# A change to a kernel

A Trainium2 kernel in raw Bass. Each change is traced through the code before it is run; then its result is given, and at the end why.

## The inputs

From the reference program:

~~~python
kernel_name = 'mk_decoder_postln_d2_seqx_r8_98fb0b'
~~~

The reference program's inputs, by name, type and shape:

~~~text
x: float32 [8, 128, 512]
ctx_4096: float32 [8, 128, 512]
mask_1x1xSxS2_ff0: float32 [1, 1, 128, 128]
L0_attn_w_down: float32 [128, 512]
L0_attn_b_down: float32 [128]
L0_attn_w_up: float32 [512, 128]
L0_attn_b_up: float32 [512]
L0_attn_gate1: float32 []
L0_attn_hy_in_w: float32 [552, 128]
L0_attn_hy_conv_w: float32 [288, 1, 7]
L0_attn_hy_conv_b: float32 [288]
L0_attn_hy_dt_bias: float32 [4]
L0_attn_hy_A_log: float32 [4]
L0_attn_hy_D: float32 [4]
L0_attn_hy_fcD_w: float32 [4, 256]
L0_attn_hy_norm_w: float32 [256]
L0_attn_hy_out_w: float32 [128, 256]
L0_xattn_Wq: float32 [1536, 512]
L0_xattn_Wk: float32 [384, 512]
L0_xattn_Wv: float32 [384, 512]
L0_xattn_Wo: float32 [512, 1536]
L0_ffn_gate_w: int32 [512, 1792]
L0_ffn_gate_z: int32 [4, 1792]
L0_ffn_gate_s: float32 [4, 1792]
L0_ffn_up_w: int32 [512, 1792]
L0_ffn_up_z: int32 [4, 1792]
L0_ffn_up_s: float32 [4, 1792]
L0_ffn_down_w: int32 [1792, 512]
L0_ffn_down_z: int32 [14, 512]
L0_ffn_down_s: float32 [14, 512]
L1_attn_w_qkv: float32 [1536, 512]
L1_attn_b_qkv: float32 [1536]
L1_attn_w_out: float32 [512, 512]
L1_attn_b_out: float32 [512]
L1_xattn_Wq: float32 [4096, 512]
L1_xattn_Wk: float32 [1024, 512]
L1_xattn_Wv: float32 [1024, 512]
L1_xattn_Wo: float32 [512, 4096]
L1_xattn_q_norm_w: float32 [128]
L1_xattn_k_norm_w: float32 [128]
L1_ffn_W: float32 [512, 512]
L1_ffn_b: float32 [512]
L1_ffn_A: float32 [8, 16, 512]
L1_ffn_B: float32 [8, 512, 16]
L1_ffn_router_W: float32 [8, 512]
L1_ffn_router_b: float32 [8]
~~~

## The kernel

This version passes the check below. Parts that the changes do not touch are left out, as marked.

~~~python
import math
from contextlib import ExitStack
import numpy as np
import concourse.bass as bass
from concourse import mybir
from concourse.alu_op_type import AluOpType as ALU
FP32 = mybir.dt.float32
F32R = mybir.dt.float32r
INT32 = mybir.dt.int32
ACT = mybir.ActivationFunctionType
AX = mybir.AxisListType.X
P = 128
B, S, D = 8, 128, 512
KC = D // P
TOK = B * S
HALF = 512
LN_EPS = 1e-5
def bc(ap, axis, shape):
    return ap.unsqueeze(axis).to_broadcast(shape)
# ... lines 20 to 23 left out
        self.xtok = sb("xtok", [P, B, D])
# ... lines 25 to 28 left out
        self.ident, self.ones = sb("ident", [P, P]), sb("ones", [P, P])
        self.minus_half = sb("minus_half", [P, 32])
# ... lines 31 to 33 left out
class Chain:
    def __init__(self, eng, sem, per=0, turn=0):
        self.eng, self.sem, self.base, self.n, self.per = eng, sem, turn * per, 0, per
    def step(self, ins):
        self.n += 1
        ins.then_inc(self.sem, 1)
        self.eng.wait_ge(self.sem, self.base + self.n)
    def end(self):
        assert self.n == self.per, (self.n, self.per)
# ... lines 43 to 67 left out
def norm_gpsimd(pool, m, s):
    pool.wait_ge(s["var"], 1)
    pool.tensor_tensor(m.rstd[:, :], m.var[:, :], m.minus_half[:, 0:B], ALU.pow).then_inc(s["rstd"], 1)
def norm_tensor(pe, m, s):
    for b in range(B):
        pe.wait_ge(s["x"], b + 1)
        if b >= 2:
            pe.wait_ge(s["lo"], b - 1)
        for c in range(KC):
            last = pe.transpose(m.norm_bank[b % 2][:, c * P:(c + 1) * P], m.xtok[:, b, c * P:(c + 1) * P], m.ident[:, :])
        last.then_inc(s["turned"], 1)
def norm_scalar(act, m, s):
    for b in range(B):
        act.wait_ge(s["turned"], b + 1)
        act.activation(m.xT_hi[:, :, b * P:(b + 1) * P], m.norm_bank[b % 2][:, :].rearrange("p (c n) -> p c n", c=KC),
                       ACT.Copy).then_inc(s["hi"], 1)
DM, DIN, DST, NH, HDIM, TAPS = 128, 256, 16, 4, 64, 7
CONV = DIN + 2 * DST
ZDT = DIN + 2 * NH
L = B
DIST = L - 1
LAYERS = 2
EXP_FLOOR = -200.0
A_LOG_CEIL = 84.0
def hydra_stage(nc, m, io, sem):
    with ExitStack() as ctx:
        def sb(name, shape, dt=FP32):
# ... lines 95 to 100 stand in the diff
        w_zdt = sb("w_zdt", [P, ZDT])
        w_xbc = sb("w_xbc", [P, CONV])
        taps = sb("taps", [P, TAPS, CONV])
        w_conv = sb("w_conv", [P, TAPS, CONV])
        conv_b = sb("conv_b", [P, CONV])
        dt_bias = sb("dt_bias", [P, NH])
        a_log = sb("a_log", [P, NH])
        d_skip = sb("d_skip", [P, NH])
        fcd = sb("fcd", [P, 2, NH])
        norm_w = sb("norm_w", [P, 2])
        w_out = sb("w_out", [P, 2, DM])
        w_up = sb("w_up", [P, D])
        b_up = sb("b_up", [P, D])
        gate = sb("gate", [P, 1])
# ... lines 115 to 120 stand in the diff
        dt_raw = sb("dt_raw", [P, L, 2, NH])
        dt = sb("dt", [P, 2, L, NH])
        sp = [sb(f"sp{i}", [P, L * 2 * NH]) for i in range(6)]
        neg_a = sb("neg_a", [P, NH])
        cb_prod = sb("cb_prod", [P, L, L, DST])
        cb = sb("cb", [P, L * L + L + 1])
# ... lines 127 to 155 stand in the diff
                sp_.dma_start(m.xtok[:, :, :], io["x"].rearrange("b s d -> s b d")).then_inc(ld["up"], 16)
                sp_.dma_start(w_up[:, :], io["w_upT"]).then_inc(ld["up"], 16)
                sp_.dma_start(b_up[:, :], io["b_up"].partition_broadcast(P)).then_inc(ld["up"], 16)
                sp_.wait_ge(s["mid"], 2)
                sp_.dma_start(xT0, io["ctxT"].rearrange("(c p) n -> p c n", p=P)).then_inc(ld["ctx"], 16)
                sp_.wait_ge(s["c_lo"], KC)
                for n, w in enumerate(("wk0", "wv0")):
                    width = KC * io[w].shape[1]
                    sp_.dma_start(m.pre[:, n * width:(n + 1) * width].rearrange("p (c n) -> p c n", c=KC),
                                  io[w].rearrange("(c p) n -> p c n", p=P)).then_inc(ld["kv"], 16)
# ... lines 166 to 171 stand in the diff
                pool.dma_start(a_log[:, :], io["a_log"].partition_broadcast(P)).then_inc(ld["small"], 16)
                pool.dma_start(d_skip[:, :], io["d_skip"].partition_broadcast(P)).then_inc(ld["small"], 16)
                pool.dma_start(gate[:, :], io["gate1"].partition_broadcast(P)).then_inc(ld["small"], 16)
                for c in range(2):
                    pool.dma_start(norm_w[:, c:c + 1], io["norm_w"][c * P:(c + 1) * P].rearrange("(p a) -> p a", a=1)).then_inc(ld["small"], 16)
                pool.dma_start(fcd[:, :, :], io["fcD_wT"].rearrange("(c p) n -> p c n", p=P)).then_inc(ld["small"], 16)
                pool.dma_start(w_out[:, :, :], io["out_wT"].rearrange("(c p) n -> p c n", p=P)).then_inc(ld["small"], 16)
                pool.memset(m.ident[:, :], 0.0).then_inc(s["ident"], 1)
                pool.wait_ge(s["ident"], 1)
                pool.affine_select(out=m.ident[:, :], in_=m.ident[:, :], compare_op=ALU.not_equal, fill=1.0, base=0,
                                   pattern=[[-1, P]], channel_multiplier=1).then_inc(s["ident"], 1)
                pool.memset(m.minus_half[:, :], -0.5).then_inc(s["consts"], 1)
                pool.memset(m.ones[:, :], 1.0).then_inc(s["consts"], 1)
                pool.wait_ge(ld["conv"], 16)
                pool.wait_ge(ld["in"], 48)
                pool.tensor_tensor(w_conv[:, :, :], taps[:, :, :], bc(w_xbc[:, :], 1, [P, TAPS, CONV]), ALU.mult).then_inc(s["wconv"], 1)
                pool.wait_ge(s["consts"], 2)
                pool.wait_ge(ld["ctx"], 16)
                for c in range(KC):
# ... lines 191 to 331 stand in the diff
                    ch.step(dve.tensor_tensor(z[:, :], z[:, :], e[:, :], ALU.mult))
                    ch.step(dve.tensor_tensor(z2[:, :], z[:, :], z[:, :], ALU.mult))
                    ch.step(dve.tensor_scalar(q[:, :], z2[:, :], 1.0 / 15, None, ALU.mult))
                    for n in (13, 11, 9, 7, 5, 3):
                        ch.step(dve.scalar_tensor_tensor(q[:, :], q[:, :], 1.0 / n, z2[:, :], ALU.add, ALU.mult))
                    ch.step(dve.scalar_tensor_tensor(q[:, :], q[:, :], 1.0, z[:, :], ALU.add, ALU.mult))
# ... lines 338 to 401 stand in the diff
    FEATS = G * HD
    KEYS = 2 * P
    UNITS = Q * B
    CTX_ITEMS = B + 2 * BLOCKS
    FILLS = UNITS
    PIECES_Q, PIECES_O = KC, BLOCKS
    STEPS = UNITS + 4
    with ExitStack() as ctx:
        def sb(name, shape, dt=FP32):
            return ctx.enter_context(nc.sbuf_tensor("xa0_" + name, shape, dt))
        def pb(name, n=HALF):
            return ctx.enter_context(nc.psum_tensor("xa0_" + name, [P, n], FP32))
        SLOT = KC * FEATS
        raw_k, raw_v = (m.pre[:, n * SLOT:(n + 1) * SLOT].rearrange("p (c n) -> p c n", c=KC) for n in range(2))
        raw_q = raw_k
        raw_o = m.pre[:, SLOT:2 * SLOT].rearrange("p (j n) -> p j n", j=BLOCKS)
        wide_hi, wide_lo = (sb(n, [P, 2, SLOT], F32R) for n in ("wide_hi", "wide_lo"))
        k_hi, k_lo, v_hi, v_lo = (w[:, n, :].rearrange("p (c n) -> p c n", c=KC) for n in range(2) for w in (wide_hi, wide_lo))
        q0_hi, q0_lo = (sb(n, [P, SLOT], F32R) for n in ("q_hi", "q_lo"))
        spare_hi, spare_lo = (x[:, 0:3, :].rearrange("p c n -> p (c n)") for x in (m.cT_hi, m.cT_lo))
        out_hi, out_lo = (x[:, 2 * TOK:2 * TOK + 2 * BLOCKS * P].rearrange("p (a n) -> p a n", a=2) for x in (spare_hi, spare_lo))
        kT = sb("kT", [P, BLOCKS, B, KEYS])
        v = sb("v", [P, B, 2, FEATS])
        qT = sb("qT", [P, 2, BLOCKS, 2 * P])
        prob = sb("prob", [P, 3, Q, KEYS])
        prT = sb("prT", [P, 2 * Q, P])
        peak, total, inv = (sb(n, [P, 3, Q]) for n in ("peak", "total", "inv"))
        score = pb("score", 4 * HALF)
# ... lines 430 to 443 left out
        def mixed(w, c):
# ... lines 445 to 451 left out
        with nc.Block() as block_:
            @block_.sync
            def _(sp):
                src = io["wq0"].rearrange("(c p) (g i n) -> p c g i n", p=P, g=G, i=Q)
# ... lines 456 to 521 left out
            def _(pe):
                def keys(out, x_hi, x_lo, j, h):
                    cols = slice(h * HALF, (h + 1) * HALF)
# ... lines 525 to 527 left out
                def values_of(out, x_hi, x_lo, b):
                    cols = slice(b * P, (b + 1) * P)
# ... lines 530 to 532 left out
                def queries(f, out):
                    p = f // 2
                    i, cols = p // 4, slice(p % 4 * 2 * P, (p % 4 + 1) * 2 * P)
# ... lines 536 to 607 left out
                def out_rows(u):
                    i = u // B
                    pe.wait_ge(s["out_lo"], u + 1)
                    pe.wait_ge(s["q"], min(u + 6, FILLS))
                    if u % B == 0:
                        pe.wait_ge(s["split_o"], PIECES_O * (i + 1))
                    if u:
                        pe.wait_ge(s["add"], u)
                    hi, lo = wo(i)
                    for j in range(BLOCKS):
                        cols = slice(j * P, (j + 1) * P)
                        last = three(pe, rows[:, :], out_hi[:, u % 2, cols], out_lo[:, u % 2, cols], hi[:, j, :], lo[:, j, :],
                                     j == 0, j == BLOCKS - 1)
                    last.then_inc(s["rows"], 1)
# ... lines 622 to 646 left out
            def _(act):
# ... lines 648 to 683 left out
                for t in range(STEPS):
# ... lines 685 to 693 left out
                    if t < UNITS:
# ... lines 695 to 697 left out
                        for r in range(G):
                            last = act.activation(prob[:, t % 3, r, :], score4[:, r, 0:KEYS], ACT.Exp, bias=peak[:, t % 3, r:r + 1],
                                                  accum_out=total[:, t % 3, r:r + 1])
# ... lines 701 to 735 left out
                        dve.tensor_tensor(m.xtok[:, b, :], m.xtok[:, b, :], rows[:, :], ALU.add).then_inc(s["add"], 1)
# ... lines 737 to 753 left out
def cross1_stage(nc, m, io, sem):
    G, HD, Q = 8, 128, 4
# ... lines 756 to 759 left out
    with ExitStack() as ctx:
        def sb(name, shape, dt=FP32):
            return ctx.enter_context(nc.sbuf_tensor("xa1_" + name, shape, dt))
        def pb(name):
            return ctx.enter_context(nc.psum_tensor("xa1_" + name, [P, HALF], FP32))
# ... lines 765 to 769 left out
        ssq, ms, rs = (sb(n, [P, Q + 1]) for n in ("ssq", "ms", "rs"))
# ... lines 771 to 777 left out
        qp, kvp, qt, kt, score, turn, mixed, rows = (pb(n) for n in ("qp", "kvp", "qt", "kt", "score", "turn", "mixed", "rows"))
# ... lines 779 to 783 left out
        with nc.Block() as block:
# ... lines 785 to 861 left out
            def _(pe):
                def project_kv(u):
                    g, b = u // B, u % B
                    cols = slice(b * P, (b + 1) * P)
# ... lines 866 to 876 left out
                def project_q(u):
                    g, b = u // B, u % B
                    cols = slice(b * P, (b + 1) * P)
# ... lines 880 to 921 left out
                def out_rows(u):
                    g = u // B
                    pe.wait_ge(s["out_lo"], u + 1)
                    if u % B == 0:
                        pe.wait_ge(s["split_o"], PIECES_O * (g + 1))
                    if u:
                        pe.wait_ge(s["add"], u)
                    for h in range(Q):
                        last = three(pe, rows[:, :], out_hi[:, u % 2, h, :], out_lo[:, u % 2, h, :],
                                     o_hi[:, g % 2, h, :], o_lo[:, g % 2, h, :], h == 0, h == Q - 1)
                    last.then_inc(s["rows"], 1)
# ... lines 933 to 968 left out
            def _(act):
# ... lines 970 to 975 left out
                for t in range(STEPS):
# ... lines 977 to 1013 left out
                    if 0 <= u < UNITS:
                        act.wait_ge(s["peak"], u + 1)
                        for h in range(Q):
                            last = act.activation(prob[:, u % 2, h, :], prob[:, u % 2, h, :], ACT.Exp, bias=peak[:, u % 2, h:h + 1],
                                                  accum_out=total[:, u % 2, h:h + 1])
# ... lines 1019 to 1044 left out
                        dve.tensor_tensor(m.xtok[:, b, :], m.xtok[:, b, :], rows[:, :], ALU.add).then_inc(s["add"], 1)
# ... lines 1046 to 1065 left out
                        dve.tensor_reduce(ssq[:, 0:Q], qn[:, :, :], AX, ALU.add).then_inc(s["ssq"], 1)
# ... lines 1067 to 1101 left out
MT = 2
TURNS = INNER // (MT * P)
WIDE = MT * P
TILES = INNER // P
def ffn_stage_inputs(sp, io, dest_q, dest_z, g, done):
    cols = slice(g * WIDE, (g + 1) * WIDE)
# ... lines 1108 to 1115 left out
def ffn0_stage(nc, m, io, sem):
    UNITS = 4 * TURNS
    RING = 6
    LAST = TURNS - 1
    with ExitStack() as ctx:
        def sb(name, shape, dt=FP32):
            return ctx.enter_context(nc.sbuf_tensor("ff_" + name, shape, dt))
        def pb(name):
            return ctx.enter_context(nc.psum_tensor("ff_" + name, [P, HALF], FP32))
# ... lines 1125 to 1139 left out
        mid, end, drain = {}, {}, []
# ... lines 1141 to 1214 left out
                def out_rows(g, b):
                    r = B * g + b
                    half = b // 4
                    pe.wait_ge(s["dn_lo"], MT * (g + 1))
                    pe.wait_ge(s["h_lo"], 4 * g + 2 * (half + 1))
                    if r >= 2:
                        pe.wait_ge(s["add"], r - 1)
                    for k in range(MT):
                        last = three(pe, rows[r % 2][:, :], h_hi[:, g % 2, k, b * P:(b + 1) * P], h_lo[:, g % 2, k, b * P:(b + 1) * P],
                                     dn_hi[:, g % 2, k, :], dn_lo[:, g % 2, k, :], k == 0, k == MT - 1)
                    last.then_inc(s["rows"], 1)
# ... lines 1226 to 1307 left out
                    dve.tensor_tensor(m.xtok[:, b, :], m.xtok[:, b, :], rows[r % 2][:, :], ALU.add).then_inc(s["add"], 1)
# ... lines 1309 to 1351 left out
AC = AH // HC
# ... lines 1353 to 1368 left out
        last = pe.transpose(bank[:, c * P:(c + 1) * P], m.xtok[:, b, c * P:(c + 1) * P], m.ident[:, :])
# ... lines 1370 to 1377 left out
def self_stage(nc, m, io, sem):
    UNITS = B * AC
    PAIR = 2 * P
    ROW = 32
    PADDED = AH * ROW
    STEPS = 4 * (B - 1) + 12
    SMALL = 3 * AC + 2
    with ExitStack() as ctx:
        def sb(name, shape, dt=FP32):
            return ctx.enter_context(nc.sbuf_tensor("sa_" + name, shape, dt))
        def pb(name, n=HALF):
            return ctx.enter_context(nc.psum_tensor("sa_" + name, [P, n], FP32))
# ... lines 1390 to 1395 left out
        KEYS = AC * 2 * PAIR
        kv = sb("kv", [P, 2, KEYS + 2 * PADDED])
# ... lines 1398 to 1405 left out
        bias = sb("bias", [P, 3, AC])
# ... lines 1407 to 1480 left out
                        pool.tensor_tensor(m.cT_lo[:, k, :], raw_c[:, k, :], raw(m.cT_hi[:, k, :]), ALU.subtract).then_inc(s["c_lo"], 1)
# ... lines 1482 to 1517 left out
                def out_rows(b):
                    pe.wait_ge(s["oT_lo"], AC * (b + 1))
                    pe.wait_ge(s["o_lo"], 1)
                    for c in range(AC):
                        last = three(pe, proj[:, :], oT_hi[:, b % 2, c, :], oT_lo[:, b % 2, c, :], wo_hi[:, c, :], wo_lo[:, c, :],
                                     c == 0, c == AC - 1)
                    last.then_inc(s["rows"], 1)
# ... lines 1525 to 1658 left out
                        dve.tensor_tensor(m.xtok[:, b, :], m.xtok[:, b, :], proj[:, :], ALU.add).then_inc(s["add"], 1)
# ... lines 1660 to 1687 left out
                        dve.tensor_copy(m.cT_hi[:, k, :], raw_c[:, k, :]).then_inc(s["c_hi"], 1)
# ... lines 1689 to 1692 left out
def lora_stage(nc, m, io, sem):
    with ExitStack() as ctx:
        def sb(name, shape, dt=FP32):
            return ctx.enter_context(nc.sbuf_tensor("lo_" + name, shape, dt))
        def pb(name):
            return ctx.enter_context(nc.psum_tensor("lo_" + name, [P, HALF], FP32))
# ... lines 1699 to 1701 left out
        bias = sb("bias", [P, D])
# ... lines 1703 to 1712 left out
        small = pb("small")
# ... lines 1714 to 1797 left out
                    dve.tensor_tensor(m.xtok[:, b, :], m.xtok[:, b, :], rows[b % 2][:, :], ALU.add).then_inc(s["add"], 1)
# ... lines 1799 to 1802 left out
def program(nc, io):
    with ExitStack() as ctx:
        def sb(name, shape, dt=FP32):
            return ctx.enter_context(nc.sbuf_tensor(name, shape, dt))
        m = Memory(sb)
        early = ctx.enter_context(ExitStack())
        m.pre = early.enter_context(nc.sbuf_tensor("pre", [P, KC * TOK], FP32))
# ... lines 1810 to 1814 left out
            def sem(name):
                used.append(nc.alloc_semaphore(name))
                return used[-1]
# ... lines 1818 to 1825 left out
    bias = slopes[:, None] * np.arange(1 - S, 1, dtype=np.float32)[None, :]
# ... lines 1827 to 1852 left out
    arrays, io = {}, {}
# ... lines 1854 to 1856 left out
        io[name] = tensor
# ... lines 1858 to 1861 left out
~~~

## The check

Each version is built for the chip and then run in the instruction-level simulator with its race detector on. The run must end, and the outputs must be finite and agree with the reference within bounds. A version can fail by a data race, a semaphore race, a deadlock, NaN or inf, wrong values, a read of memory that it has not written, or a refusal by the build. The simulator fills memory that was never written with NaN and refuses most reads of bytes that still belong to an earlier tile.

## Change 1, to the kernel above

~~~diff
--- before.py
+++ after.py
@@ -95,6 +95,7 @@
             return ctx.enter_context(nc.sbuf_tensor("hy_" + name, shape, dt))
         def pb(name, n=HALF):
             return ctx.enter_context(nc.psum_tensor("hy_" + name, [P, n], FP32))
+        PRODS, GATED = 3, 4
         xT0 = m.pre[:, :].rearrange("p (c n) -> p c n", c=KC)
         w_down = sb("w_down", [P, KC, DM])
         b_down = sb("b_down", [P, 1])
@@ -115,6 +116,7 @@
         mix = sb("mix", [P, 2])
         x_mid = sb("x_mid", [P, TOK])
         uT = sb("uT", [P, TOK])
+        u_tok = sb("u_tok", [P, 2, DM])
         z_act = sb("z_act", [P, L, DIN])
         xbc = sb("xbc", [P, L, CONV])
         xsT = sb("xsT", [P, 2, TOK])
@@ -127,29 +129,32 @@
         seg = sb("seg", [P, 2, DIST, L, NH])
         dec = sb("dec", [P, 2, DIST, L, NH])
         mixw = sb("mixw", [P, (L * L + L + 1) * NH])
-        prod = [sb(f"prod{i}", [P, L, DIN]) for i in range(2)]
-        yz = sb("yz", [P, L, DIN])
+        prod = [sb(f"prod{i}", [P, L, DIN]) for i in range(PRODS)]
+        yz = sb("yz", [P, GATED, DIN])
         junk = sb("junk", [P, DIN])
         ssq = sb("ssq", [P, L])
         msq = sb("msq", [P, L])
         rms = sb("rms", [P, L])
-        yT = sb("yT", [P, 2, TOK])
+        yT = sb("yT", [P, 2, 2, P])
         hm = sb("hm", [P, TOK])
         bank = [pb(f"bank{i}") for i in range(6)]
         skip_bank = pb("skip_bank", L * NH)
-        ld = {n: sem("hy_ld_" + n) for n in ("x", "gelu", "in", "conv", "small", "up", "ctx", "kv")}
+        ld = {n: sem("hy_ld_" + n) for n in ("x0", "x1", "gelu", "in", "conv", "small", "up", "ctx", "kv")}
         s = {n: sem("hy_" + n) for n in (
-            "ident", "consts", "mid", "mid_act", "u", "wconv", "alpha", "alpha_exp", "a_exp", "na", "z_mm",
+            "ident", "consts", "mid", "mid_act", "wconv", "w_out", "alpha", "alpha_exp", "a_exp", "na", "z_mm",
             "z_out", "c_mm", "c_out", "xbc", "xs_tr", "xs_T", "skip", "chain", "pool", "sp_in", "sp_exp",
-            "seg", "dec", "w_ok", "prod", "y_mm", "yz", "ssq", "msq", "rms", "yn", "y_tr", "y_T", "o_mm",
-            "mixed", "up_mm", "xres", "resid", "c_hi", "c_lo")}
+            "seg", "dec", "prod", "half", "y_mm", "yz", "ssq", "msq", "rms", "y_tr", "y_T", "o_mm", "o_out",
+            "u_tr", "u", "mixed", "up_mm", "xres", "resid", "c_hi", "c_lo")}
+        def token(t):
+            return slice(t * P, (t + 1) * P)
         with nc.Block() as block:
             @block.sync
             def _(sp_):
-                for c in range(KC):
-                    sp_.dma_start(xT0[:, c, :], io["xT"].rearrange("(c p) n -> p c n", p=P)[:, c, :]).then_inc(ld["x"], 16)
                 sp_.dma_start(w_down[:, :, :], io["w_downT"].rearrange("(c p) n -> p c n", p=P)).then_inc(ld["gelu"], 16)
                 sp_.dma_start(b_down[:, :], io["b_down"].rearrange("(p a) -> p a", a=1)).then_inc(ld["gelu"], 16)
+                for h in range(2):
+                    cols = slice(h * HALF, (h + 1) * HALF)
+                    sp_.dma_start(xT0[:, :, cols], io["xT"].rearrange("(c p) n -> p c n", p=P)[:, :, cols]).then_inc(ld[f"x{h}"], 16)
                 sp_.dma_start(w_zdt[:, 0:DIN], io["in_wT"][:, 0:DIN]).then_inc(ld["in"], 16)
                 sp_.dma_start(w_zdt[:, DIN:ZDT], io["in_wT"][:, DIN + CONV:DIN + CONV + 2 * NH]).then_inc(ld["in"], 16)
                 sp_.dma_start(w_xbc[:, :], io["in_wT"][:, DIN:DIN + CONV]).then_inc(ld["in"], 16)
@@ -166,6 +171,13 @@
                 sp_.wait_ge(ld["kv"], 32)
             @block.gpsimd
             def _(pool):
+                def halves(n, t):
+                    pool.wait_ge(s["prod"], n + 1)
+                    x = prod[n % PRODS]
+                    pool.tensor_tensor(x[:, 0:L // 2, :], x[:, 0:L // 2, :], x[:, L // 2:L, :], ALU.add).then_inc(s["half"], 1)
+                def root(n, t):
+                    pool.wait_ge(s["msq"], n + 1)
+                    pool.tensor_tensor(rms[:, t:t + 1], msq[:, t:t + 1], m.minus_half[:, 0:1], ALU.pow).then_inc(s["rms"], 1)
                 pool.dma_start(taps[:, :, :], io["conv_w"].partition_broadcast(P)).then_inc(ld["conv"], 16)
                 pool.dma_start(conv_b[:, :], io["conv_b"].partition_broadcast(P)).then_inc(ld["small"], 16)
                 pool.dma_start(dt_bias[:, :], io["dt_bias"].partition_broadcast(P)).then_inc(ld["small"], 16)
@@ -191,141 +203,188 @@
                     pool.tensor_tensor(m.cT_hi[:, c:c + 1, :], xT0[:, c:c + 1, :], bc(m.ones[:, 0:1], 2, [P, 1, TOK]), ALU.mult).then_inc(s["c_hi"], 1)
                     pool.wait_ge(s["c_hi"], c + 1)
                     pool.tensor_tensor(m.cT_lo[:, c, :], xT0[:, c, :], raw(m.cT_hi[:, c, :]), ALU.subtract).then_inc(s["c_lo"], 1)
-                with pool.Fori(0, LAYERS) as i:
-                    pool.wait_ge(s["msq"], i + 1)
-                    pool.tensor_tensor(rms[:, :], msq[:, :], m.minus_half[:, 0:L], ALU.pow).then_inc(s["rms"], 1)
+                for i in range(LAYERS):
+                    for t in range(L + 3):
+                        if t < L:
+                            halves(L * i + t, t)
+                        if t >= 3:
+                            root(L * i + t - 3, t - 3)
             @block.tensor
             def _(pe):
-                pe.wait_ge(ld["x"], 16 * KC)
+                def z_and_dt(i, t):
+                    u = uT if i else x_mid
+                    if i:
+                        pe.wait_ge(s["u"], L * i - 1 if t == 0 else L * i)
+                    else:
+                        pe.wait_ge(s["mid_act"], t // 4 + 1)
+                    if t >= 2:
+                        pe.wait_ge(s["z_out"], L * i + t - 1)
+                    pe.matmul(bank[t % 2][:, 0:ZDT], u[:, token(t)], w_zdt[:, :], start=True, stop=True).then_inc(s["z_mm"], 1)
+                def conv(i, t):
+                    u = uT if i else x_mid
+                    if t >= 4:
+                        pe.wait_ge(s["c_out"], L * i + t - 3)
+                    first = max(0, TAPS - 1 - t)
+                    for k in range(first, TAPS):
+                        last = pe.matmul(bank[2 + t % 4][:, 0:CONV], u[:, token(t - (TAPS - 1) + k)], w_conv[:, k, :],
+                                         start=k == first, stop=k == TAPS - 1)
+                    last.then_inc(s["c_mm"], 1)
+                def turn_xs(i, t):
+                    n = L * i + t
+                    pe.wait_ge(s["xbc"], n + 1)
+                    pe.wait_ge(s["z_out"], L * i + L)
+                    if t >= 2:
+                        pe.wait_ge(s["xs_T"], n - 1)
+                    for c in range(2):
+                        last = pe.transpose(bank[t % 2][:, c * P:(c + 1) * P], xbc[:, t, c * P:(c + 1) * P], m.ident[:, :])
+                    last.then_inc(s["xs_tr"], 1)
+                def skip(i, t):
+                    pe.wait_ge(s["xs_T"], L * i + t + 1)
+                    for c in range(2):
+                        last = pe.matmul(skip_bank[:, t * NH:(t + 1) * NH], xsT[:, c, token(t)], fcd[:, c, :], start=c == 0, stop=c == 1)
+                    last.then_inc(s["skip"], 1)
+                def mixed_sum(i, t):
+                    n = L * i + t
+                    pe.wait_ge(s["half"], n + 1)
+                    if t >= 2:
+                        pe.wait_ge(s["yz"], n - 1)
+                    for src in range(L // 2):
+                        last = pe.matmul(bank[2 + t % 2][:, 0:DIN], m.ident[:, :], prod[n % PRODS][:, src, :], start=src == 0, stop=src == L // 2 - 1)
+                    last.then_inc(s["y_mm"], 1)
+                def turn_y(i, t):
+                    n = L * i + t
+                    pe.wait_ge(s["yz"], n + 1)
+                    if t >= 2:
+                        pe.wait_ge(s["y_T"], n - 1)
+                    for c in range(2):
+                        last = pe.transpose(bank[4 + t % 2][:, c * P:(c + 1) * P], yz[:, t % GATED, c * P:(c + 1) * P], m.ident[:, :])
+                    last.then_inc(s["y_tr"], 1)
+                def project_out(i, t):
+                    n = L * i + t
+                    pe.wait_ge(s["y_T"], n + 1)
+                    if t >= 2:
+                        pe.wait_ge(s["u"], n - 1)
+                    for c in range(2):
+                        last = pe.matmul(bank[t % 2][:, 0:DM], yT[:, t % 2, c, :], w_out[:, c, :], start=c == 0, stop=c == 1)
+                    last.then_inc(s["o_mm"], 1)
+                def turn_u(i, t):
+                    n = L * i + t
+                    pe.wait_ge(s["o_out"], n + 1)
+                    pe.transpose(bank[t % 2][:, DM:2 * DM], u_tok[:, t % 2, :], m.ident[:, :]).then_inc(s["u_tr"], 1)
                 pe.wait_ge(ld["gelu"], 32)
                 for h in range(2):
+                    pe.wait_ge(ld[f"x{h}"], 16)
                     for c in range(KC):
                         last = pe.matmul(bank[h][:, :], w_down[:, c, :], xT0[:, c, h * HALF:(h + 1) * HALF],
                                          start=c == 0, stop=c == KC - 1)
                     last.then_inc(s["mid"], 1)
-                pe.wait_ge(s["wconv"], 1)
+                pe.wait_ge(ld["in"], 48)
                 pe.wait_ge(s["ident"], 2)
-                pe.wait_ge(ld["small"], 16 * 9)
-                with pe.Fori(0, LAYERS) as i:
-                    pe.wait_ge(s["u"], 2 * i + 2)
+                for i in range(LAYERS):
                     for t in range(L):
+                        z_and_dt(i, t)
+                    if i == 0:
+                        pe.wait_ge(s["wconv"], 1)
+                        pe.wait_ge(s["w_out"], 2)
+                    for t in range(L):
+                        conv(i, t)
                         if t >= 2:
-                            pe.wait_ge(s["z_out"], L * i + t - 1)
-                        pe.matmul(bank[t % 2][:, 0:ZDT], uT[:, t * P:(t + 1) * P], w_zdt[:, :],
-                                  start=True, stop=True).then_inc(s["z_mm"], 1)
-                        if t >= 2:
-                            pe.wait_ge(s["c_out"], L * i + t - 1)
-                        first = max(0, TAPS - 1 - t)
-                        for k in range(first, TAPS):
-                            src = t - (TAPS - 1) + k
-                            last = pe.matmul(bank[2 + t % 2][:, 0:CONV], uT[:, src * P:(src + 1) * P], w_conv[:, k, :],
-                                             start=k == first, stop=k == TAPS - 1)
-                        last.then_inc(s["c_mm"], 1)
-                    for t in range(L):
-                        pe.wait_ge(s["xbc"], L * i + t + 1)
-                        if t >= 2:
-                            pe.wait_ge(s["xs_T"], L * i + t - 1)
-                        for c in range(2):
-                            last = pe.transpose(bank[4 + t % 2][:, c * P:(c + 1) * P], xbc[:, t, c * P:(c + 1) * P], m.ident[:, :])
-                        last.then_inc(s["xs_tr"], 1)
-                    for t in range(L):
-                        pe.wait_ge(s["xs_T"], L * i + t + 1)
-                        for c in range(2):
-                            last = pe.matmul(skip_bank[:, t * NH:(t + 1) * NH], xsT[:, c, t * P:(t + 1) * P], fcd[:, c, :],
-                                             start=c == 0, stop=c == 1)
-                    last.then_inc(s["skip"], 1)
-                    for t in range(L):
-                        pe.wait_ge(s["prod"], L * i + t + 1)
-                        if t >= 2:
-                            pe.wait_ge(s["yz"], L * i + t - 1)
-                        for src in range(L):
-                            last = pe.matmul(bank[t % 2][:, 0:DIN], m.ident[:, :], prod[t % 2][:, src, :],
-                                             start=src == 0, stop=src == L - 1)
-                        last.then_inc(s["y_mm"], 1)
-                    for t in range(L):
-                        pe.wait_ge(s["yn"], L * i + t + 1)
-                        if t >= 2:
-                            pe.wait_ge(s["y_T"], 2 * (L * i + t - 1))
-                        for c in range(2):
-                            last = pe.transpose(bank[2 + t % 2][:, c * P:(c + 1) * P], yz[:, t, c * P:(c + 1) * P], m.ident[:, :])
-                        last.then_inc(s["y_tr"], 1)
-                    for h in range(2):
-                        pe.wait_ge(s["y_T"], 2 * (L * i + L))
-                        for c in range(2):
-                            last = pe.matmul(bank[4 + h][:, :], w_out[:, c, :], yT[:, c, h * HALF:(h + 1) * HALF],
-                                             start=c == 0, stop=c == 1)
-                        last.then_inc(s["o_mm"], 1)
+                            turn_xs(i, t - 2)
+                        if t >= 4:
+                            skip(i, t - 4)
+                    for t in range(L - 2, L):
+                        turn_xs(i, t)
+                    for t in range(L - 4, L):
+                        skip(i, t)
+                    for t in range(L + 4):
+                        if t < L:
+                            mixed_sum(i, t)
+                        if 2 <= t < L + 2:
+                            turn_y(i, t - 2)
+                        if 3 <= t < L + 3:
+                            project_out(i, t - 3)
+                        if t >= 4:
+                            turn_u(i, t - 4)
                 pe.wait_ge(ld["up"], 48)
                 for b in range(B):
                     pe.wait_ge(s["mixed"], b // 4 + 1)
                     if b >= 2:
                         pe.wait_ge(s["resid"], b - 1)
-                    pe.matmul(bank[b % 2][:, :], hm[:, b * P:(b + 1) * P], w_up[:, :], start=True, stop=True).then_inc(s["up_mm"], 1)
+                    pe.matmul(bank[2 + b % 2][:, :], hm[:, token(b)], w_up[:, :], start=True, stop=True).then_inc(s["up_mm"], 1)
             @block.scalar
             def _(act):
+                def silu_xbc(i, t):
+                    act.wait_ge(s["c_out"], L * i + t + 1)
+                    act.activation(xbc[:, t, :], xbc[:, t, :], ACT.Silu).then_inc(s["xbc"], 1)
+                def out_xsT(i, t):
+                    act.wait_ge(s["xs_tr"], L * i + t + 1)
+                    act.activation(xsT[:, :, token(t)], bank[t % 2][:, 0:DIN].rearrange("p (c n) -> p c n", c=2), ACT.Copy).then_inc(s["xs_T"], 1)
+                def square(i, t):
+                    n = L * i + t
+                    act.wait_ge(s["yz"], n + 1)
+                    if n:
+                        act.wait_ge(s["ssq"], n)
+                    act.activation(junk[:, :], yz[:, t % GATED, :], ACT.Square, accum_out=ssq[:, t:t + 1]).then_inc(s["ssq"], 1)
+                def out_yT(i, t):
+                    act.wait_ge(s["y_tr"], L * i + t + 1)
+                    if L * i + t >= 2:
+                        act.wait_ge(s["o_mm"], L * i + t - 1)
+                    act.activation(yT[:, t % 2, :, :], bank[4 + t % 2][:, 0:DIN].rearrange("p (c n) -> p c n", c=2), ACT.Copy).then_inc(s["y_T"], 1)
+                def out_rows(i, t):
+                    n = L * i + t
+                    act.wait_ge(s["o_mm"], n + 1)
+                    act.wait_ge(s["rms"], n + 1)
+                    if n >= 2:
+                        act.wait_ge(s["u_tr"], n - 1)
+                    act.activation(u_tok[:, t % 2, :], bank[t % 2][:, 0:DM], ACT.Copy, scale=rms[:, t:t + 1]).then_inc(s["o_out"], 1)
+                def out_uT(i, t):
+                    act.wait_ge(s["u_tr"], L * i + t + 1)
+                    act.activation(uT[:, token(t)], bank[t % 2][:, DM:2 * DM], ACT.Copy).then_inc(s["u"], 1)
                 for h in range(2):
                     act.wait_ge(s["mid"], h + 1)
                     act.activation(x_mid[:, h * HALF:(h + 1) * HALF], bank[h][:, :], ACT.Gelu, bias=b_down[:, :]).then_inc(s["mid_act"], 1)
-                for h in range(2):
-                    act.wait_ge(s["mid_act"], h + 1)
-                    act.activation(uT[:, h * HALF:(h + 1) * HALF], x_mid[:, h * HALF:(h + 1) * HALF], ACT.Copy).then_inc(s["u"], 1)
                 act.wait_ge(ld["small"], 16 * 9)
                 act.activation(sp[0][:, 0:1], gate[:, :], ACT.Exp, scale=-1.0).then_inc(s["alpha_exp"], 1)
                 act.wait_ge(s["na"], 1)
                 act.activation(neg_a[:, :], a_log[:, :], ACT.Exp).then_inc(s["a_exp"], 1)
-                with act.Fori(0, LAYERS) as i:
+                for i in range(LAYERS):
                     for t in range(L):
                         act.wait_ge(s["z_mm"], L * i + t + 1)
                         act.activation(z_act[:, t, :], bank[t % 2][:, 0:DIN], ACT.Silu)
                         act.activation(dt_raw[:, t, :, :].rearrange("p a h -> p (a h)"), bank[t % 2][:, DIN:ZDT], ACT.Copy).then_inc(s["z_out"], 1)
-                        act.wait_ge(s["c_out"], L * i + t + 1)
-                        act.activation(xbc[:, t, :], xbc[:, t, :], ACT.Silu).then_inc(s["xbc"], 1)
                     act.wait_ge(s["sp_in"], i + 1)
                     act.activation(sp[1][:, :], sp[0][:, :], ACT.Exp).then_inc(s["sp_exp"], 1)
                     for t in range(L):
-                        act.wait_ge(s["xs_tr"], L * i + t + 1)
-                        act.activation(xsT[:, :, t * P:(t + 1) * P], bank[4 + t % 2][:, 0:DIN].rearrange("p (c n) -> p c n", c=2),
-                                       ACT.Copy).then_inc(s["xs_T"], 1)
-                    act.wait_ge(s["seg"], i + 1)
-                    act.activation(dec[:, :, :, :, :], dec[:, :, :, :, :], ACT.Exp).then_inc(s["dec"], 1)
-                    for t in range(L):
-                        act.wait_ge(s["yz"], L * i + t + 1)
-                        if t:
-                            act.wait_ge(s["ssq"], L * i + t)
-                        act.activation(junk[:, :], yz[:, t, :], ACT.Square, accum_out=ssq[:, t:t + 1]).then_inc(s["ssq"], 1)
-                    for t in range(L):
-                        act.wait_ge(s["y_tr"], L * i + t + 1)
-                        for c in range(2):
-                            act.activation(yT[:, c, t * P:(t + 1) * P], bank[2 + t % 2][:, c * P:(c + 1) * P], ACT.Copy,
-                                           scale=norm_w[:, c:c + 1]).then_inc(s["y_T"], 1)
-                    for h in range(2):
-                        act.wait_ge(s["o_mm"], 2 * i + h + 1)
-                        act.activation(uT[:, h * HALF:(h + 1) * HALF], bank[4 + h][:, :], ACT.Copy).then_inc(s["u"], 1)
+                        silu_xbc(i, t)
+                        if t == 5:
+                            act.wait_ge(s["seg"], i + 1)
+                            act.activation(dec[:, :, :, :, :], dec[:, :, :, :, :], ACT.Exp).then_inc(s["dec"], 1)
+                        if t >= 2:
+                            out_xsT(i, t - 2)
+                    for t in range(L - 2, L):
+                        out_xsT(i, t)
+                    for t in range(2, L + 4):
+                        if t < L + 2:
+                            square(i, t - 2)
+                            out_yT(i, t - 2)
+                        if 3 <= t < L + 3:
+                            out_rows(i, t - 3)
+                        if t >= 4:
+                            out_uT(i, t - 4)
             @block.vector
             def _(dve):
-                dve.memset(seg[:, :, :, :, :], 0.0).then_inc(s["pool"], 1)
-                dve.wait_ge(ld["small"], 16 * 9)
-                dve.tensor_scalar(a_log[:, :], a_log[:, :], A_LOG_CEIL, None, ALU.min).then_inc(s["na"], 1)
-                dve.wait_ge(s["alpha_exp"], 1)
-                pre = Chain(dve, s["alpha"])
-                pre.step(dve.tensor_scalar(sp[2][:, 0:1], sp[0][:, 0:1], 1.0, None, ALU.add))
-                pre.step(dve.reciprocal(sp[3][:, 0:1], sp[2][:, 0:1]))
-                pre.step(dve.tensor_scalar(mix[:, 0:1], sp[3][:, 0:1], 1.0, None, ALU.add))
-                pre.step(dve.tensor_scalar(mix[:, 1:2], sp[3][:, 0:1], -1.0, 1.0, ALU.mult, ALU.add))
-                dve.wait_ge(s["a_exp"], 1)
-                pre.step(dve.tensor_scalar(neg_a[:, :], neg_a[:, :], -1.0, None, ALU.mult))
-                dve.wait_ge(s["pool"], 1)
-                with dve.Fori(0, LAYERS) as i:
-                    ch = Chain(dve, s["chain"], 47, i)
-                    for t in range(L):
-                        dve.wait_ge(s["c_mm"], L * i + t + 1)
-                        dve.tensor_tensor(xbc[:, t, :], bank[2 + t % 2][:, 0:CONV], conv_b[:, :], ALU.add).then_inc(s["c_out"], 1)
+                ch = Chain(dve, s["chain"])
+                v, e, z, z2, q = sp[2], sp[1], sp[3], sp[4], sp[5]
+                def conv_bias(i, t):
+                    dve.wait_ge(s["c_mm"], L * i + t + 1)
+                    dve.tensor_tensor(xbc[:, t, :], bank[2 + t % 4][:, 0:CONV], conv_b[:, :], ALU.add).then_inc(s["c_out"], 1)
+                def softplus_in(i):
                     dve.wait_ge(s["z_out"], L * i + L)
-                    v, e, z, z2, q = sp[2], sp[1], sp[3], sp[4], sp[5]
                     ch.step(dve.tensor_tensor(v[:, :].rearrange("p (a t h) -> p a t h", a=2, h=NH),
                                               dt_raw[:, :, :, :].rearrange("p t a h -> p a t h"),
                                               dt_bias[:, :].unsqueeze(1).unsqueeze(1).to_broadcast([P, 2, L, NH]), ALU.add))
                     dve.scalar_tensor_tensor(sp[0][:, :], v[:, :], -1.0, v[:, :], ALU.mult, ALU.min).then_inc(s["sp_in"], 1)
+                def softplus_out(i):
                     dve.wait_ge(s["sp_exp"], i + 1)
                     ch.step(dve.tensor_scalar(q[:, :], e[:, :], 2.0, None, ALU.add))
                     ch.step(dve.reciprocal(z[:, :], q[:, :]))
@@ -338,64 +397,110 @@
                     ch.step(dve.tensor_scalar(v[:, :], v[:, :], 0.0, None, ALU.max))
                     ch.step(dve.scalar_tensor_tensor(dt[:, :, :, :].rearrange("p a t h -> p (a t h)"), q[:, :], 2.0, v[:, :],
                                                      ALU.mult, ALU.add))
+                def distances():
                     for d in range(1, DIST):
                         n = DIST - d
                         dve.tensor_tensor(seg[:, 0, d, 0:n, :], seg[:, 0, d - 1, 0:n, :], dt[:, 0, d:d + n, :], ALU.add).then_inc(s["chain"], 1)
                         ch.n += 1
                         ch.step(dve.tensor_tensor(seg[:, 1, d, d + 1:L, :], seg[:, 1, d - 1, d + 1:L, :], dt[:, 1, 1:1 + n, :], ALU.add))
+                def exponents():
                     ch.step(dve.tensor_tensor(dec[:, :, :, :, :].rearrange("p a d s h -> p (a d s) h"),
                                               seg[:, :, :, :, :].rearrange("p a d s h -> p (a d s) h"),
                                               bc(neg_a[:, :], 1, [P, 2 * DIST * L, NH]), ALU.mult))
                     dve.tensor_scalar(dec[:, :, :, :, :], dec[:, :, :, :, :], EXP_FLOOR, None, ALU.max).then_inc(s["seg"], 1)
+                def decays(i):
+                    dve.wait_ge(s["dec"], i + 1)
+                    for a in range(2):
+                        ch.step(dve.tensor_tensor(dec[:, a, :, :, :], dec[:, a, :, :, :], bc(dt[:, a, :, :], 1, [P, DIST, L, NH]), ALU.mult))
+                def diag(t0, s0, n):
+                    o = (L * t0 + s0) * NH
+                    return mixw[:, o:o + n * (L + 1) * NH].rearrange("p (n k) -> p n k", k=(L + 1) * NH)[:, :, 0:NH]
+                def cdiag(t0, s0, n):
+                    o = L * t0 + s0
+                    return cb[:, o:o + n * (L + 1)].rearrange("p (n k) -> p n k", k=L + 1)[:, :, 0:1].to_broadcast([P, n, NH])
+                def mixing_weights(i):
                     dve.wait_ge(s["xbc"], L * i + L)
                     ch.step(dve.tensor_tensor(cb_prod[:, :, :, :], bc(xbc[:, :, DIN + DST:CONV], 2, [P, L, L, DST]),
                                               bc(xbc[:, :, DIN:DIN + DST], 1, [P, L, L, DST]), ALU.mult))
                     ch.step(dve.tensor_reduce(cb[:, 0:L * L], cb_prod[:, :, :, :].rearrange("p t s n -> p (t s) n"), AX, ALU.add))
-                    dve.wait_ge(s["dec"], i + 1)
-                    for a in range(2):
-                        ch.step(dve.tensor_tensor(dec[:, a, :, :, :], dec[:, a, :, :, :], bc(dt[:, a, :, :], 1, [P, DIST, L, NH]), ALU.mult))
-                    def diag(t0, s0, n):
-                        o = (L * t0 + s0) * NH
-                        return mixw[:, o:o + n * (L + 1) * NH].rearrange("p (n k) -> p n k", k=(L + 1) * NH)[:, :, 0:NH]
-                    def cdiag(t0, s0, n):
-                        o = L * t0 + s0
-                        return cb[:, o:o + n * (L + 1)].rearrange("p (n k) -> p n k", k=L + 1)[:, :, 0:1].to_broadcast([P, n, NH])
                     for d in range(DIST):
                         n = DIST - d
                         dve.tensor_tensor(diag(d + 1, 0, n), cdiag(d, 0, n), dec[:, 0, d, 0:n, :], ALU.mult).then_inc(s["chain"], 1)
                         dve.tensor_tensor(diag(0, d + 1, n), cdiag(1, d + 1, n), dec[:, 1, d, d + 1:L, :], ALU.mult).then_inc(s["chain"], 1)
                         ch.n += 2
-                    dve.wait_ge(s["skip"], i + 1)
+                    dve.wait_ge(s["skip"], L * i + L)
                     ch.step(dve.tensor_tensor(diag(0, 0, L), skip_bank[:, :].rearrange("p (t h) -> p t h", h=NH),
                                               bc(d_skip[:, :], 1, [P, L, NH]), ALU.add))
-                    ch.end()
-                    for t in range(L + 1):
+                def products(i, t):
+                    n = L * i + t
+                    if n >= PRODS:
+                        dve.wait_ge(s["y_mm"], n - PRODS + 1)
+                    dve.tensor_tensor(prod[n % PRODS][:, :, :].rearrange("p s (h n) -> p s h n", h=NH),
+                                      xbc[:, :, 0:DIN].rearrange("p s (h n) -> p s h n", h=NH),
+                                      bc(mixw[:, t * L * NH:(t + 1) * L * NH].rearrange("p (s h) -> p s h", h=NH), 3,
+                                         [P, L, NH, HDIM]), ALU.mult).then_inc(s["prod"], 1)
+                def gated(i, t):
+                    n = L * i + t
+                    dve.wait_ge(s["y_mm"], n + 1)
+                    if n >= GATED:
+                        dve.wait_ge(s["y_tr"], n - GATED + 1)
+                        dve.wait_ge(s["ssq"], n - GATED + 1)
+                    dve.tensor_tensor(yz[:, t % GATED, :], bank[2 + t % 2][:, 0:DIN], z_act[:, t, :], ALU.mult).then_inc(s["yz"], 1)
+                def mean_square(i, t):
+                    dve.wait_ge(s["ssq"], L * i + t + 1)
+                    dve.tensor_scalar(msq[:, t:t + 1], ssq[:, t:t + 1], 1.0 / DIN, 1e-5, ALU.mult, ALU.add).then_inc(s["msq"], 1)
+                dve.memset(seg[:, :, :, :, :], 0.0).then_inc(s["pool"], 1)
+                dve.wait_ge(ld["small"], 16 * 9)
+                dve.tensor_scalar(a_log[:, :], a_log[:, :], A_LOG_CEIL, None, ALU.min).then_inc(s["na"], 1)
+                for c in range(2):
+                    dve.tensor_scalar(w_out[:, c, :], w_out[:, c, :], norm_w[:, c:c + 1], None, ALU.mult).then_inc(s["w_out"], 1)
+                dve.wait_ge(s["alpha_exp"], 1)
+                pre = Chain(dve, s["alpha"])
+                pre.step(dve.tensor_scalar(sp[2][:, 0:1], sp[0][:, 0:1], 1.0, None, ALU.add))
+                pre.step(dve.reciprocal(sp[3][:, 0:1], sp[2][:, 0:1]))
+                pre.step(dve.tensor_scalar(mix[:, 0:1], sp[3][:, 0:1], 1.0, None, ALU.add))
+                pre.step(dve.tensor_scalar(mix[:, 1:2], sp[3][:, 0:1], -1.0, 1.0, ALU.mult, ALU.add))
+                dve.wait_ge(s["a_exp"], 1)
+                pre.step(dve.tensor_scalar(neg_a[:, :], neg_a[:, :], -1.0, None, ALU.mult))
+                dve.wait_ge(s["pool"], 1)
+                for i in range(LAYERS):
+                    if i == LAYERS - 1:
+                        for h in range(2):
+                            cols = slice(h * HALF, (h + 1) * HALF)
+                            pre.step(dve.tensor_scalar(x_mid[:, cols], x_mid[:, cols], mix[:, 0:1], None, ALU.mult))
+                    softplus_in(i)
+                    conv_bias(i, 0)
+                    conv_bias(i, 1)
+                    softplus_out(i)
+                    conv_bias(i, 2)
+                    conv_bias(i, 3)
+                    conv_bias(i, 4)
+                    distances()
+                    conv_bias(i, 5)
+                    exponents()
+                    if i == 0:
+                        dve.wait_ge(ld["up"], 48)
+                        dve.scalar_tensor_tensor(m.xtok[:, :, :], m.xtok[:, :, :], 2.0, bc(b_up[:, :], 1, [P, B, D]),
+                                                 ALU.mult, ALU.add).then_inc(s["xres"], 1)
+                    conv_bias(i, 6)
+                    decays(i)
+                    conv_bias(i, 7)
+                    mixing_weights(i)
+                    for t in range(L + 3):
                         if t < L:
-                            if t >= 2:
-                                dve.wait_ge(s["y_mm"], L * i + t - 1)
-                            dve.tensor_tensor(prod[t % 2][:, :, :].rearrange("p s (h n) -> p s h n", h=NH),
-                                              xbc[:, :, 0:DIN].rearrange("p s (h n) -> p s h n", h=NH),
-                                              bc(mixw[:, t * L * NH:(t + 1) * L * NH].rearrange("p (s h) -> p s h", h=NH), 3,
-                                                 [P, L, NH, HDIM]), ALU.mult).then_inc(s["prod"], 1)
-                        if t:
-                            dve.wait_ge(s["y_mm"], L * i + t)
-                            dve.tensor_tensor(yz[:, t - 1, :], bank[(t - 1) % 2][:, 0:DIN], z_act[:, t - 1, :], ALU.mult).then_inc(s["yz"], 1)
-                    dve.wait_ge(s["ssq"], L * i + L)
-                    dve.tensor_scalar(msq[:, :], ssq[:, :], 1.0 / DIN, 1e-5, ALU.mult, ALU.add).then_inc(s["msq"], 1)
-                    dve.wait_ge(s["rms"], i + 1)
-                    for t in range(L):
-                        dve.tensor_scalar(yz[:, t, :], yz[:, t, :], rms[:, t:t + 1], None, ALU.mult).then_inc(s["yn"], 1)
-                dve.wait_ge(ld["up"], 48)
-                dve.scalar_tensor_tensor(m.xtok[:, :, :], m.xtok[:, :, :], 2.0, bc(b_up[:, :], 1, [P, B, D]), ALU.mult, ALU.add).then_inc(s["xres"], 1)
+                            products(i, t)
+                        if 2 <= t < L + 2:
+                            gated(i, t - 2)
+                        if t >= 3:
+                            mean_square(i, t - 3)
+                dve.wait_ge(s["xres"], 1)
                 for h in range(2):
                     cols = slice(h * HALF, (h + 1) * HALF)
-                    dve.wait_ge(s["u"], 2 * LAYERS + h + 1)
-                    pre.step(dve.tensor_scalar(x_mid[:, cols], x_mid[:, cols], mix[:, 0:1], None, ALU.mult))
+                    dve.wait_ge(s["u"], L * (LAYERS - 1) + 4 * (h + 1))
                     dve.scalar_tensor_tensor(hm[:, cols], uT[:, cols], mix[:, 1:2], x_mid[:, cols], ALU.mult, ALU.add).then_inc(s["mixed"], 1)
-                dve.wait_ge(s["xres"], 1)
                 for b in range(B):
                     dve.wait_ge(s["up_mm"], b + 1)
-                    dve.tensor_tensor(m.xtok[:, b, :], m.xtok[:, b, :], bank[b % 2][:, :], ALU.add).then_inc(s["resid"], 1)
+                    dve.tensor_tensor(m.xtok[:, b, :], m.xtok[:, b, :], bank[2 + b % 2][:, :], ALU.add).then_inc(s["resid"], 1)
 def cross0_stage(nc, m, io, sem):
     G, HD, Q = 4, 96, 4
     ROW, BLOCKS = 32, 3
~~~

### Trace

1. The hunks in order.
- Constants `PRODS, GATED = 3, 4`.
- New `u_tok`; `prod` goes from 2 to 3 buffers; `yz` holds 4 tokens, `yT` 2.
- Semaphores: `x` splits into `x0`, `x1`; `w_out`, `half`, `o_out`, `u_tr` are added, `yn` is gone; `u` now counts tokens.
- Sync loads `xT0` by column halves.
- Pool gains `halves` (in-place add on `prod`) and `root` (one column of `rms`).
- PE is unrolled: all `z_and_dt` first on banks 0/1, `conv` on banks 2 to 5, `turn_xs` on banks 0/1, then a pipeline of `mixed_sum` (2/3), `turn_y` (4/5), `project_out` and `turn_u` (0/1).
- ACT drops the copy of `x_mid` into `uT`, takes on `out_rows` and `out_uT`, and reorders.
- DVE folds `norm_w` into `w_out`, uses one `Chain`, interleaves `conv_bias`, and moves the `xtok` and `x_mid` scaling earlier. The last up-projection uses banks 2/3.

2. Space. `prod` adds 8*256*4 = 8192 bytes and `u_tok` 1024. `yz` gives back 4096 and `yT` 8192 - 2048 = 6144. The net is -1024 bytes per partition, so no space question arises here.

3. Sync. `w_down` and `b_down` give `gelu` 32; each half gives its own semaphore 16. PE waits `ld["gelu"], 32`, then `ld[f"x{h}"], 16` before half h. Each wait asks for the full count, so every byte of the half has landed.

4. The start of PE, ACT and the banks. The down projection writes `bank[h][:, :]` for h = 0, 1 and increments `mid`. ACT reads it with `act.activation(x_mid[...], bank[h][:, :], ACT.Gelu, ...)` and increments `mid_act`. Formerly PE waited for `s["u"], 2 * i + 2` before layer 0; the copies behind that count waited on both Gelus, so that block covered both banks. It has been removed.
The new wait is `pe.wait_ge(s["mid_act"], t // 4 + 1)`. For t = 0 the value is 1: Gelu 0 has read bank 0, and `z_and_dt(0, 0)` writes bank 0. Closed for t = 0.
For t = 1 the value is again 1. The write is `bank[1][:, 0:ZDT]`, 264 columns of the bank that Gelu 1 reads. Does anything else order Gelu 1 before it?

5. Candidates. `if t >= 2: pe.wait_ge(s["z_out"], ...)` does not apply at t = 1. `pe.wait_ge(ld["in"], 48)` counts three loads, which Sync issues with no wait on ACT shown. `s["ident"], 2` comes from Pool's memset and affine select. `mid` is PE's own increment. None passes through `mid_act` = 2.
Only t = 2 (`z_out` >= 1, which ACT raises after both Gelus) would be ordered, and t = 4 asks for `mid_act` 2. The write at t = 1 is therefore unordered against the read by Gelu 1.

6. Do they meet in time? Gelu 1 may start only when the last half-1 matmul completes. PE then has nothing left to wait for once `mid_act` is 1 and `in` and `ident` are in: it runs the 264-column fp32 matmul into bank 0, then the one into bank 1, while Gelu 1 streams 512 columns of bank 1. By the Trainium skill's page on PSUM, a TensorE write and a ScalarE read of one bank and quadrant at once raise `PSUM_COLLISION`, and nothing arbitrates; semaphores must guard by bank. All 128 partitions are touched by both. Late `in` loads could hide the overlap in one run, but they supply no order. This is a data race on PSUM.

7. Remaining places, layer 0. `conv(0, t)` uses banks 2 to 5; t = 4 waits `c_out` >= 1, so bank 2 is drained. `turn_xs(0, 0)` waits `xbc` 1 and `z_out` 8, so banks 0/1 are free of z. `turn_xs(0, 2)` waits `xs_T` 1. All closed by those waits.

8. Could the interleaving block? ACT at t = 5 waits `seg`, raised by `exponents`, which follows `conv_bias(i, 5)`. PE's `conv(5)` comes after `turn_xs(2)` and `skip(0)` in trip 4, needing `xbc` 3 and `xs_T` 1; ACT gives `xs_T` 1 in its trip 2, ahead of the `seg` wait. `conv_bias(6)` needs `conv(6)`, preceded by `turn_xs(3)` (xbc 4, xs_T 2) and `skip(1)` (xs_T 2): both come by ACT's trip 3. `decays` needs `dec`, issued before `silu_xbc(6)`. No cycle.

9. The mixing pipeline. `products(3)` waits `y_mm` >= 1, so slot 0 is read out. `halves(3)` waits `prod` 4, and `mixed_sum(3)` waits `half` 4 and `yz` 2, so bank 3 is drained. `gated(4)` waits `y_tr` 1 and `ssq` 1 before rewriting `yz` slot 0. `out_yT(2)` waits `o_mm` 1. `project_out(2)` waits `u` 1, covering both halves of bank 0. `turn_u(0)` waits `o_out` 1. Pool's `root` trails by three tokens behind `msq`; DVE's `mean_square(t-3)` needs only an `ssq` that ACT raises from an earlier `yz`. Progress is sound, including t = 7 with the tails.

10. Layer change. `z_and_dt(1, 0)` waits `u` 7: token 6 was the last user of bank 0, and token 0 of `uT` is written. `z_and_dt(1, 1)` waits 8, covering bank 1. `conv(1, ...)` follows, so banks 2 to 5 have been drained through `yz` and `y_T`. `z_act` is rewritten only after those waits, hence after `gated(0, ...)`. The new scaling of `x_mid` by `mix` runs after all layer-0 convolutions were drained. `hm` waits `u` 12 and 16, matching 8 + 4(h + 1).

11. Algebra and operands. `rms` per row commutes with the projection, and `norm_w` per contraction row sits in `w_out`; `s["w_out"], 2` guards it. Pool touches only SBUF, and matmul outputs stay inside a bank.

12. Weighing. Values, waits and slots elsewhere close; the open item is `z_and_dt(0, 1)` writing bank 1 on `mid_act` 1 while Gelu 1 reads it. Wrong values in the second half of `x_mid` could follow from it, but the missing order is met first, at the very start. The forecast is a data race on that bank.

Verdict before the run: it fails with a data race (chance of passing: 6 in 100).

### Result

The version failed with a data race.

~~~text
PsumBankConflict: PSUM bank conflict (core 0): Activation READ(hy_bank1) and the earlier PE WRITE(hy_bank1) both use PSUM bank 1, partitions 0-31, and nothing orders them: the earlier instruction is PE instruction #10 and engine Activation is only synchronized with PE instructions through #8.
Prior Instruction I-186 :  PE Matmult wait:S[hy_mid_act]>=1 out=[dt.float32@hy_bank1_set:[[512, 128], [1, 264]]] in=[dt.float32@hy_w_zdt_set:[[264, 128], [1, 264]], dt.float32@hy_x_mid_set+128:[[1024, 128], [1, 128]]] start_tensor_calc=True stop_tensor_calc=True tile_size=(128, 128) tile_position=(0, 0)  update:S[hy_z_mm]++1
Current Instruction I-703 : ACT Activation wait:S[hy_mid]>=2 out=[dt.float32@hy_x_mid_set+512:[[1024, 128], [1, 512]]] in=[dt.float32@hy_bank1_set:[[512, 128], [1, 512]], dt.float32@hy_b_down_set:[[1, 128], [1, 1]], 1, 0] func=ActivationFunctionType.Gelu  update:S[hy_mid_act]++1
~~~

## Trying a fix

Steps 4 to 6 found this fault. PE #10 is `z_and_dt(0, 1)`, 264 columns into `hy_bank1` on `hy_mid_act` >= 1; the reader is Gelu 1, whose `hy_mid` >= 2 covers PE only through matmul #8. Token 1 must wait for both Gelus.

~~~diff
--- before.py
+++ after.py
@@ -217,5 +217,5 @@
                         pe.wait_ge(s["u"], L * i - 1 if t == 0 else L * i)
                     else:
-                        pe.wait_ge(s["mid_act"], t // 4 + 1)
+                        pe.wait_ge(s["mid_act"], min(t + 1, 2))
                     if t >= 2:
                         pe.wait_ge(s["z_out"], L * i + t - 1)
~~~

Token 0 still waits for Gelu 0, which frees bank 0; token 1 now waits for count 2, raised when Gelu 1 has read bank 1. Both halves of `x_mid` are then written for every later token. Both Gelus need only `mid`, which PE raises earlier, so no cycle arises. The later bank reuses and the layer change recount cleanly; the remaining risk is a fault in the long interleaving that the early stop hid. Chance of passing: 88 in 100.

The patched version passed the check.

The pass confirms that raising the wait at token 1 is enough for the check; the patched version was not run on a chip. It cures the fault and gives up the overlap of `z_and_dt(0, 1)` with Gelu 1; tokens 2 and 3 were already held by `z_out`. "Token 1 must wait for both Gelus" holds while token 1 writes bank 1 and Gelu 1 reads it: a bank without a pending reader would also serve. The printed lines show no other place to mend.

## Why change 1 failed

The deciding rule, in the PSUM page of the Trainium skill, is that accesses by two engines to one bank and quadrant need an order. In the passing kernel `pe.wait_ge(s["u"], 2 * i + 2)` stood before the first z matmul, and the second of the two copies raising `u` waited on `mid_act` 2. A chip is harmed: the write can destroy projection values before Gelu reads them, or collide.

The trace in hindsight. The forecast was right, by the real cause. Steps 4 and 5 decided it. Recounted: 264 columns, the net of -1024 bytes, the waits `u` 7, 12 and 16, and the trips of step 8 all hold. A wording in step 9 slips, without effect on the forecast: `root` trails `halves` by three tokens and waits for the `msq` of its own token. So does step 1's "uses one `Chain`": `ch` now serves both layers, but `pre` stays as a second `Chain` on `alpha`.

On step 6's remark that late `in` loads could hide the overlap, the message lists the PE write as the earlier access, so they did not put it after the read in this run; it reports a missing order, not an overlap in time. The wrong values of step 12 were not seen as such, since the run stopped at the missing order; the patched version removes their source too. The later steps' closures agree with the patched version's pass in the simulator. No step rested on left-out lines.

To carry over. When a removed copy or wait is replaced by a finer wait tied to the data read, check separately, bank by bank, that the new wait, or another one, still orders the write after the other engines' earlier accesses to the same PSUM bank and quadrant.
